# A change to a kernel

A Trainium2 kernel in raw Bass. Each change is traced through the code before it is run; then its result is given, and at the end why.

## The inputs

The reference program's inputs, by name, type and shape:

~~~text
x: float32 [16, 256, 128]
ctx_1024: float32 [16, 64, 128]
L0_attn_gamma: float32 [128]
L0_attn_w_q: float32 [128, 1024]
L0_attn_w_kv: float32 [128, 2048]
L0_attn_null_kv: float32 [16, 4, 64]
L0_attn_q_scale: float32 [64]
L0_attn_k_scale: float32 [64]
L0_attn_w_out: float32 [1024, 128]
L0_xattn_wq: float32 [16, 8, 8]
L0_xattn_bq: float32 [16, 8]
L0_xattn_wk: float32 [16, 8, 8]
L0_xattn_bk: float32 [16, 8]
L0_xattn_wv: float32 [16, 8, 8]
L0_xattn_bv: float32 [16, 8]
L0_xattn_wo: float32 [128, 128]
L0_xattn_bo: float32 [128]
L0_ffn_W1: float32 [8, 512, 128]
L0_ffn_b1: float32 [8, 512]
L0_ffn_W2: float32 [8, 128, 512]
L0_ffn_b2: float32 [8, 128]
~~~

## The kernel

This version passes the check below. Parts that the changes do not touch are left out, as marked.

~~~python
import math
from contextlib import ExitStack
import numpy as np
import concourse.bass as bass
from concourse import mybir
F32 = mybir.dt.float32
F32R = mybir.dt.float32r
ALU = mybir.AluOpType
ACT = mybir.ActivationFunctionType
AX = mybir.AxisListType
P = 128
NB, SEQ = 16, 256
NT = SEQ // P
H, DH = 16, 64
HP = H // 2
HD = H * DH
NULLS = 2
NN = H * NULLS
CTX = 64
XH, XD = 16, 8
XHALF = 8
GROUPS = 8
INTER = 512
OC = INTER // P
# ... lines 25 to 35 left out
XC = 4
# ... lines 37 to 39 left out
class Steps:
    def __init__(self, sem):
        self.sem, self.n, self.offset = sem, 0, 0
    def mark(self, ins):
        ins.then_inc(self.sem, 1)
        self.n += 1
# ... lines 46 to 50 left out
        self.offset, self.before, self.per_turn = i * per_turn, self.n, per_turn
# ... lines 52 to 59 left out
def need(eng, sem, value):
    if not (isinstance(value, int) and value <= 0):
        eng.wait_ge(sem, value)
def program(nc, x, ctxT, gamma, w_q, w_kv, wqT, wvT, wout, nk, nvT, q_scale, k_scale,
            xwq, xwk, xwv, xbq, xbk, xbv, xwoT, xbo, w1b, w2T, b2, ident_in, dist_in, nullbias_in,
            hmask_in, hmask2_in, out):
    with ExitStack() as ctx:
        def sb(name, shape, dt=F32):
            return ctx.enter_context(nc.sbuf_tensor(name, shape, dt))
        def sem(name):
            return ctx.enter_context(nc.semaphore(name))
        psS = [ctx.enter_context(nc.psum_tensor(f"psS{k}", [P, 512], F32)) for k in range(2)]
        psT = [ctx.enter_context(nc.psum_tensor(f"psT{k}", [P, 512], F32)) for k in range(2)]
        psJ = [ctx.enter_context(nc.psum_tensor(f"psJ{k}", [P, 512], F32)) for k in range(2)]
        psY = [ctx.enter_context(nc.psum_tensor(f"psY{k}", [P, 512], F32)) for k in range(2)]
# ... lines 75 to 81 stand in the diff
        kscale = sb("kscale", [P, 1])
        wqk_hi = sb("wqk_hi", [P, 2 * HD], F32R)
# ... lines 84 to 86 left out
        m_hi = sb("m_hi", [P, H * P], F32R)
        m_lo = sb("m_lo", [P, H * P], F32R)
# ... lines 89 to 100 stand in the diff
        w12raw = sb("w12raw", [P, 2, P])
        w12 = sb("w12", [P, 2, P])
        xin = sb("xin", [P, NT, P])
        xn = sb("xn", [P, NT, P])
        xnT_hi = sb("xnT_hi", [P, SEQ], F32R)
        xnT_lo = sb("xnT_lo", [P, SEQ], F32R)
# ... lines 107 to 117 left out
        qT = sb("qT", [P, HP, SEQ])
        kT = sb("kT", [P, HP, SEQ])
# ... lines 120 to 129 left out
        pT = [sb(f"pT{k}", [P, 512]) for k in range(4)]
        r1 = sb("r1", [P, NT, P])
# ... lines 132 to 142 stand in the diff
        xrden = sb("xrden", [P, NT, XH])
        xpT = [sb(f"xpT{k}", [P, 512]) for k in range(2)]
# ... lines 145 to 147 left out
        x2T = sb("x2T", [P, SEQ])
# ... lines 149 to 166 left out
        ctxT_s = xp[0][:].rearrange("p h k -> p (h k)")
# ... lines 168 to 176 left out
        g_loaded = sem("g_loaded")
# ... lines 178 to 185 left out
        kvx_ready = sem("kvx_ready")
# ... lines 187 to 194 left out
        pv_done = sem("pv_done")
        y_ready = sem("y_ready")
# ... lines 197 to 203 stand in the diff
        xpv_done = sem("xpv_done")
        y2_ready = sem("y2_ready")
# ... lines 206 to 218 left out
        rn_ready = sem("rn_ready")
# ... lines 220 to 223 left out
        nulld_ready = sem("nulld_ready")
        rden_ready = sem("rden_ready")
# ... lines 226 to 233 stand in the diff
        y2_added = sem("y2_added")
        x2_ready = sem("x2_ready")
# ... lines 236 to 242 left out
        kvx_copied = sem("kvx_copied")
# ... lines 244 to 252 left out
        pnT_copied = sem("pnT_copied")
        pT_copied_act = sem("pT_copied_act")
# ... lines 255 to 261 stand in the diff
        x2T_copied = sem("x2T_copied")
        qk_normed = sem("qk_normed")
        probs_normed = sem("probs_normed")
# ... lines 265 to 270 stand in the diff
        out_dram = out.rearrange("b (t p) d -> p b t d", p=P)
        w1_dram = w1b.rearrange("g (c p) h -> p g c h", p=P)
        w2_dram = w2T.rearrange("g (c p) h -> p g c h", p=P)
        FIRST = 2
        TURNS = (NB - 2 - FIRST) // 2
        def schedule(eng, iteration, steps=None, per_turn=0):
# ... lines 277 to 285 left out
            for i in range(NB - 2, NB):
# ... lines 287 to 293 left out
        def _(sp):
# ... lines 295 to 300 left out
            sp.dma_start(nkrow[:, 0:DH], nk).then_inc(n_loaded, 16)
            sp.dma_start(nksc[:, 0:DH], q_scale.rearrange("d a -> a d").broadcast_to([NN, DH])).then_inc(n_loaded, 16)
            sp.dma_start(nksc[:, DH:2 * DH], k_scale.rearrange("d a -> a d").broadcast_to([NN, DH])).then_inc(n_loaded, 16)
# ... lines 304 to 307 left out
            for half in range(2):
                sp.dma_start(qks2[half * DH:(half + 1) * DH, 0:1], q_scale).then_inc(s_loaded, 16)
                sp.dma_start(qks2[half * DH:(half + 1) * DH, 1:2], k_scale).then_inc(s_loaded, 16)
# ... lines 311 to 322 stand in the diff
            def ffn_load(g):
# ... lines 324 to 345 left out
            sp.wait_ge(x3_ready, NB - 1)
            sp.dma_start(out_dram[:, NB - 2], x3[:]).then_inc(stored, 16)
            sp.wait_ge(x3_ready, NB)
            sp.dma_start(out_dram[:, NB - 1], x3[:]).then_inc(stored, 16)
            sp.wait_ge(stored, 16 * NB)
        @block.tensor
        def _(pe):
            read = {}
            def take(bank, read_by, value):
                if bank in read:
                    need(pe, *read[bank])
                read[bank] = (read_by, value)
# ... lines 358 to 365 left out
            def merged_nulls():
# ... lines 367 to 369 left out
                for h in list(range(0, H, 2)) + list(range(1, H, 2)):
                    r = slice(DH * (h % 2), DH * (h % 2) + DH)
                    mm = pe.matmul(psT[h % 2][:, NULLS * (h // 2):NULLS * (h // 2 + 1)], wqT_s[r, h // 2, :],
                                   nkT[r, NULLS * h:NULLS * (h + 1)], start=True, stop=True)
                mm.then_inc(wn_ready, 1)
            def merged_values(c):
                if c == 0:
                    pe.wait_ge(vo_loaded, 16 * 2)
                take(f'S{c % 2}', m_split, c + 1)
                for j, h in enumerate(score_heads(0, c)):
                    r = slice(DH * (h % 2), DH * (h % 2) + DH)
                    mm = pe.matmul(psS[c % 2][:, P * j:P * (j + 1)], wvT_s[r, h // 2, :],
                                   wout_s[r, h // 2, :], start=True, stop=True)
                mm.then_inc(m_ready, 1)
            def null_values():
                take('T0', nullv_copied, 1)
                for p in range(HP):
                    mm = pe.matmul(psT[0][0:NN, 0:P], nvT_s[:, p, :], wout_s[:, p, :],
# ... lines 388 to 398 stand in the diff
                for t in range(NT):
                    mm = pe.transpose(psJ[0][:, P * t:P * (t + 1)], xn[:, t, :], ident[:])
                mm.then_inc(xnT_ready, 1)
            def project_qk(n, c):
# ... lines 403 to 407 left out
                if c in QK_ACT:
                    take(f'J{c % 2}', qk_copied_act, chunks_to(QK_ACT, n, c))
                else:
                    take(f'J{c % 2}', qk_copied_dve, chunks_to(QK_DVE, n, c))
                tok, col = slice(P * t, P * (t + 1)), slice(512 * j, 512 * (j + 1))
                split_product(psJ[c % 2][:], xnT_hi[:, tok], xnT_lo[:, tok],
                              wqk_hi[:, col], wqk_lo[:, col]).then_inc(qk_ready, 1)
            def project_nulls(n):
# ... lines 416 to 418 left out
                for t in range(NT):
                    tok = slice(P * t, P * (t + 1))
                    mm = split_product(psJ[0][:, NN * t:NN * (t + 1)], xnT_hi[:, tok], xnT_lo[:, tok],
                                       wn_hi[:], wn_lo[:])
                mm.then_inc(nullraw_ready, 1)
            def project_v(n, c):
# ... lines 425 to 431 left out
                tok, col = slice(P * t, P * (t + 1)), slice(512 * j, 512 * (j + 1))
                split_product(psJ[c % 2][:], xnT_hi[:, tok], xnT_lo[:, tok],
                              m_hi[:, col], m_lo[:, col]).then_inc(v_ready, 1)
            def turn_qk(n, c):
# ... lines 436 to 439 left out
                for j in range(4):
                    col = HD * isk + P * (4 * half + j)
                    mm = pe.transpose(psS[isk][:, P * j:P * (j + 1)], qk[t][:, col:col + P], ident[:])
                mm.then_inc(qkT_ready, 1)
            def scores(b, t, c):
# ... lines 445 to 450 left out
                for j, h in enumerate(score_heads(t, c)):
                    r = slice(DH * (h % 2), DH * (h % 2) + DH)
                    mm = pe.matmul(psS[k][:, keys * j:keys * (j + 1)], qT[r, h // 2, P * t:P * (t + 1)],
                                   kT[r, h // 2, 0:keys], start=True, stop=True)
                mm.then_inc(scores_ready, 1)
# ... lines 456 to 460 left out
            def turn_probs(b, c):
# ... lines 462 to 465 left out
                for j in range(4):
                    blk = 4 * (c - first) + j
                    h, kt = blk // (t + 1), blk % (t + 1)
                    mm = pe.transpose(psT[c % 2][:, P * j:P * (j + 1)], pr[t][:, h, P * kt:P * (kt + 1)], ident[:])
                mm.then_inc(probsT_ready, 1)
            def weigh_values(b, c):
# ... lines 472 to 477 left out
                for j in range(4):
                    blk = 4 * (c - first) + j
                    h, kt = blk // (t + 1), blk % (t + 1)
                    mm = pe.matmul(psY[t][:, 0:P], pT[c % 4][:, P * j:P * (j + 1)], val[:, kt, P * h:P * (h + 1)],
                                   start=(blk == 0), stop=False)
                mm.then_inc(pv_done, 1)
            def turn_nulls(b, t):
                pe.wait_ge(pnn_ready, NT * b + t + 1)
                take('J1', pnT_copied, NT * b + t + 1)
                pe.transpose(psJ[1][0:NN, 0:P], pnn[:, t, :], ident[:]).then_inc(nullT_ready, 1)
            def weigh_nulls(b, t):
                pe.wait_ge(pnT_copied, NT * b + t + 1)
                pe.matmul(psY[t][:, 0:P], pnT[:, t, :], null_v[:], start=False, stop=True).then_inc(y_ready, 1)
            def x1_turn(b):
                pe.wait_ge(x1_ready, b + 1)
                take('J1', x1T_copied, b + 1)
                for t in range(NT):
                    mm = pe.transpose(psJ[1][:, P * t:P * (t + 1)], x1[:, t, :], ident[:])
# ... lines 496 to 526 stand in the diff
                for c in range(OC):
                    mm = pe.matmul(psJ[0][:, 0:P + 1], w2s[:, c, :], w1s[:, c, :], start=(c == 0), stop=(c == OC - 1))
                mm.then_inc(w12raw_ready, 1)
            def turn_ffn(g):
                pe.wait_ge(w12raw_copied, 2 * g + 2)
                take('J1', w12_copied, g + 1)
                for k in range(2):
                    mm = pe.transpose(psJ[1][:, P * k:P * (k + 1)], w12raw[:, k, :], ident[:])
                mm.then_inc(w12_ready, 1)
            def turn_cross_probs(b, k):
                t, half = k // 2, k % 2
                pe.wait_ge(xprobs_normed, NT * b + t + 1)
                if k >= 2:
                    pe.wait_ge(xpT_copied, XC * b + k - 1)
                for j in range(4):
                    p = 4 * half + j
# ... lines 543 to 556 stand in the diff
                for t in range(NT):
                    mm = pe.transpose(psJ[0][:, P * t:P * (t + 1)], x2[:, t, :], ident[:])
                mm.then_inc(x2T_ready, 1)
            def feed_forward(b, g):
# ... lines 561 to 563 left out
                for t in range(NT):
                    mm = pe.matmul(psY[0][:, P * t:P * (t + 1)], x2T[:, P * t:P * (t + 1)], w12[:, 0, :],
                                   start=True, stop=True)
                mm.then_inc(h2_ready, 1)
# ... lines 568 to 587 left out
            def iteration(i, w, g):
# ... lines 589 to 618 left out
                if c:
# ... lines 620 to 642 stand in the diff
                    if k + 2 < PC:
# ... lines 644 to 653 left out
                if c:
                    pe.wait_ge(y_added, NT * i + 1)
                    turn_cross_probs(i - 1, 0)
                    turn_cross_probs(i - 1, 1)
                for k in range(4):
                    if a and k < 3:
# ... lines 660 to 671 stand in the diff
                        turn_qk(i + 1, 2 * k + 1)
# ... lines 673 to 676 left out
                    if a and c and k == 3:
# ... lines 678 to 696 stand in the diff
        def _(dve):
# ... lines 698 to 703 left out
            def ln_begin(name, src, tiles, count):
                for t in tiles:
                    steps.mark(dve.bn_stats(st[name][:, t, :], src[:, t, :]))
                wait_apart(dve_step, steps.value())
                for t in tiles:
                    steps.mark(dve.bn_aggr(mv[name][:, t, :], st[name][:, t, :]))
                steps.wait(dve)
                a, z = tiles[0], tiles[-1] + 1
                dve.tensor_scalar(ve[name][:, a:z], mv[name][:, a:z, 1], EPS, None, ALU.add).then_inc(var_ready[name], 1)
# ... lines 713 to 718 left out
            def ln_end(name, src, dst, tiles, count):
# ... lines 720 to 723 left out
                for t in tiles:
                    last = dve.tensor_scalar(dst[:, t, :], src[:, t, :], mv[name][:, t, 0:1], rs[name][:, t:t + 1],
# ... lines 726 to 729 left out
            def scale_rows():
                dve.wait_ge(s_loaded, 16 * 4)
                dve.scalar_tensor_tensor(out=kscale[:], in0=qks2[:, 0:1], scalar=-ATTN_SCALE * SEED_SCALE,
                                         in1=qks2[:, 1:2], op0=ALU.mult, op1=ALU.mult).then_inc(kscale_ready, 1)
            def split_wqk(c):
                dve.wait_ge(wq_loaded if c < 2 else wk_loaded, 16)
                col = slice(512 * c, 512 * (c + 1))
                steps.mark(dve.tensor_copy(wqk_hi[:, col], wqk_raw[:, col]))
                steps.wait(dve)
                dve.tensor_tensor(wqk_lo[:, col], wqk_raw[:, col], wqk_hi[:, col].bitcast(F32),
                                  ALU.subtract).then_inc(wsplit_ready, 1)
# ... lines 741 to 758 left out
            def split_wn():
# ... lines 760 to 765 left out
                for r in range(2):
                    last = dve.tensor_tensor(lo[:, :, r, :], ps[r], hi[:, :, r, :].bitcast(F32), ALU.subtract)
# ... lines 768 to 816 left out
            def copy_qk(n, c):
                t, j = c // 4, c % 4
                dve.wait_ge(qk_ready, QK_CHUNKS * n + c + 1)
                dve.tensor_copy(qk[t][:, 512 * j:512 * (j + 1)], psJ[c % 2][:]).then_inc(qk_copied_dve, 1)
            def copy_v(n, c):
                dve.wait_ge(v_ready, V_CHUNKS * n + c + 1)
                dve.tensor_copy(val[:, c // 4, 512 * (c % 4):512 * (c % 4) + 512], psJ[c % 2][:]).then_inc(v_copied_dve, 1)
            def copy_qT(n, k):
                t, half = k // 2, k % 2
                dve.wait_ge(qkT_ready, 4 * NT * n + 2 * k + 1)
                dve.tensor_copy(qT[:, 4 * half:4 * half + 4, P * t:P * (t + 1)],
                                psS[0][:].rearrange("p (c k) -> p c k", c=4)).then_inc(qT_copied, 1)
            def mask_scores(b, t, chunks):
                keys = P if t == 0 else SEQ
                for c in chunks:
                    wait_apart(scores_ready, PC * b + (0 if t == 0 else TILE_PC[0]) + c + 1)
                    for j, h in enumerate(score_heads(t, c)):
                        dve.tensor_tensor_reduce(pr[t][:, h, :], psS[c % 2][:, keys * j:keys * (j + 1)],
                                                 alibi[:, h, SEQ - keys:SEQ], 1.0, nullmin[:, t, h:h + 1],
                                                 ALU.add, ALU.min, nmin[:, t, h:h + 1]).then_inc(scores_masked, 1)
            def null_shift(b, t):
                dve.wait_ge(scores_masked, NT * H * b + H * (t + 1))
                dve.tensor_tensor(nulld[:, t, :].rearrange("p (h n) -> p h n", n=NULLS),
                                  nmin[:, t, :].unsqueeze(2).broadcast_to([P, H, NULLS]),
                                  nullneg[:, t, :].rearrange("p (h n) -> p h n", n=NULLS),
                                  ALU.subtract).then_inc(nulld_ready, 1)
            def denominators(b, t):
# ... lines 844 to 848 left out
                dve.tensor_tensor(pnn[:, t, :].rearrange("p (h n) -> p h n", n=NULLS), dparts[:, t, :, 1:1 + NULLS],
                                  rden[:, t, :].unsqueeze(2).broadcast_to([P, H, NULLS]),
                                  ALU.mult).then_inc(pnn_ready, 1)
            def copy_pT(b, c):
                dve.wait_ge(probsT_ready, PC * b + c + 1)
                need(dve, pv_done, PC * b + c - 3)
                dve.tensor_copy(pT[c % 4][:], psT[c % 2][:]).then_inc(pT_copied_dve, 1)
            def add_y(b, t):
# ... lines 857 to 859 left out
                dve.tensor_tensor(r1[:, t, :], psY[t][:, 0:P], xres[:, t, :], ALU.add).then_inc(y_added, 1)
            def ln2_begin(b):
                dve.wait_ge(y_added, NT * (b + 1))
# ... lines 863 to 883 stand in the diff
                dve.wait_ge(xscores_ready, XC * b + k + 1)
                s = psS[half][:].rearrange("p (h k) -> p h k", h=8)
                steps.mark(dve.tensor_reduce(xmax[:, t, hs], s, AX.X, ALU.max))
                steps.wait(dve)
                dve.tensor_tensor(xp[t][:, hs, :], s, xmax[:, t, hs].unsqueeze(2).broadcast_to([P, 8, CTX]),
                                  ALU.subtract).then_inc(xs_sub, 1)
            def cross_denominators(b, t):
                dve.wait_ge(xexp_done, NT * b + t + 1)
                steps.mark(dve.tensor_reduce(xden[:, t, :], xp[t][:], AX.X, ALU.add))
# ... lines 893 to 899 stand in the diff
            def ln3_begin(b):
# ... lines 901 to 904 left out
            def add_h2(b):
                dve.wait_ge(h2_ready, b + 1)
                dve.wait_ge(x2b_ready, b + 1)
                dve.tensor_tensor(r3[:], psY[0][:, 0:SEQ].rearrange("p (t d) -> p t d", t=NT), x2b[:],
                                  ALU.add).then_inc(h2_added, 1)
                dve.wait_ge(h2_added, b + 1)
                ln_begin("ln4", r3, (0, 1), b + 1)
            def ln4_end(b):
                need(dve, stored, 16 * b)
# ... lines 914 to 944 left out
            dve.wait_ge(b_loaded, 16)
# ... lines 946 to 951 stand in the diff
            def iteration(i, w, g):
                d, a, c, e = stages(i)
                need(dve, probsT_ready, PC * (i - 1) + TILE_PC[0])
# ... lines 955 to 961 left out
                need(dve, probsT_ready, PC * i)
# ... lines 963 to 983 left out
                    cross_shift(i - 1, 2)
# ... lines 985 to 992 stand in the diff
                if a:
# ... lines 994 to 1014 left out
                if a:
# ... lines 1016 to 1022 stand in the diff
                    copy_qT(i + 1, 0)
# ... lines 1024 to 1055 left out
        def _(act):
            steps = Steps(act_step)
            act.preload_act_table_set("natural_log_exp_and_others")
            def rsqrt_seed(v, tmp, res, scale):
                steps.mark(act.activation(tmp, v, ACT.Ln, scale=scale))
# ... lines 1061 to 1069 left out
            def make_alibi(heads):
                act.wait_ge(a_loaded, 16)
                for h in heads:
                    act.activation(alibi[:, h, :], dist, ACT.Copy, scale=float(slopes()[h])).then_inc(alibi_ready, 1)
            def copy_nkT():
# ... lines 1075 to 1087 stand in the diff
                act.activation(qk[t][:, 512 * j:512 * (j + 1)], psJ[c % 2][:], ACT.Copy).then_inc(qk_copied_act, 1)
            def square_qk(n, t, half):
                act.wait_ge(qk_copied_act, chunks_to(QK_ACT, n, 4 * t + 2 * half + 1))
                act.wait_ge(qk_copied_dve, chunks_to(QK_DVE, n, 4 * t + 2 * half + 1))
                if half == 0:
                    need(act, ssq_ready, NT * n + t)
                col = slice(HD * half, HD * (half + 1))
                act.activation(sq[:, col], qk[t][:, col], ACT.Square).then_inc(qk_squared, 1)
# ... lines 1096 to 1098 left out
            def copy_nullraw(n):
                act.wait_ge(nullraw_ready, n + 1)
                act.activation(nullraw[:].rearrange("p t n -> p (t n)"), psJ[0][:, 0:NT * NN],
                               ACT.Copy).then_inc(nullraw_copied, 1)
            def copy_v(n, c):
                act.wait_ge(v_ready, V_CHUNKS * n + c + 1)
                act.activation(val[:, c // 4, 512 * (c % 4):512 * (c % 4) + 512], psJ[c % 2][:],
                               ACT.Copy).then_inc(v_copied_act, 1)
# ... lines 1107 to 1112 left out
            def exponentials(b, t, chunks):
                for c in chunks:
                    for j, h in enumerate(score_heads(t, c)):
                        act.wait_ge(scores_masked, NT * H * b + H * t + len(score_heads(t, c)) * c + j + 1)
                        act.activation(pr[t][:, h, :], pr[t][:, h, :], ACT.Exp, bias=nmin[:, t, h:h + 1], scale=-1.0,
# ... lines 1118 to 1122 left out
            def copy_pnT(b, t):
                act.wait_ge(nullT_ready, NT * b + t + 1)
                act.activation(pnT[:, t, :], psJ[1][0:NN, 0:P], ACT.Copy).then_inc(pnT_copied, 1)
            def copy_pT(b, c):
                act.wait_ge(probsT_ready, PC * b + c + 1)
                need(act, pv_done, PC * b + c - 3)
                act.activation(pT[c % 4][:], psT[c % 2][:], ACT.Copy).then_inc(pT_copied_act, 1)
            def copy_x1T(b):
                act.wait_ge(x1T_ready, b + 1)
# ... lines 1132 to 1147 stand in the diff
                act.activation(w12raw[:, 1, :], psJ[0][:, P:P + 1].broadcast_to([P, P]), ACT.Identity,
                               bias=b2s[:]).then_inc(w12raw_copied, 1)
            def copy_w12(g):
                act.wait_ge(w12_ready, g + 1)
# ... lines 1152 to 1158 stand in the diff
                act.activation(x2T[:], psJ[0][:, 0:SEQ], ACT.Copy).then_inc(x2T_copied, 1)
            ln_seed("ln1", (0, 1), 1)
# ... lines 1161 to 1184 left out
            def iteration(i, w, g):
# ... lines 1186 to 1216 left out
                if c:
                    cross_exponentials(i - 1, 1)
# ... lines 1219 to 1227 stand in the diff
                if w:
                    copy_w12raw(g)
# ... lines 1230 to 1250 left out
                if a:
                    copy_v(i + 1, 1)
# ... lines 1253 to 1258 stand in the diff
                if a:
                    copy_kT(i + 1, 0)
# ... lines 1261 to 1272 left out
                if a and c:
                    ln_seed("ln4", (0, 1), i)
# ... lines 1275 to 1287 stand in the diff
        @block.gpsimd
        def _(pool):
            def norm_qk(n, t):
                pool.wait_ge(rn_ready, NT * n + t + 1)
                for k in range(2):
                    v = qk[t][:, HD * k:HD * (k + 1)].rearrange("p (h d) -> p h d", d=DH)
                    pool.tensor_tensor(v, v, rn[:, t, H * k:H * (k + 1)].unsqueeze(2).broadcast_to([P, H, DH]),
                                       ALU.mult).then_inc(qk_normed, 1)
            def norm_probs(b, t):
# ... lines 1297 to 1299 left out
                for c in range(TILE_PC[t]):
                    hs = slice(heads * c, heads * (c + 1))
                    pool.tensor_tensor(pr[t][:, hs, :], pr[t][:, hs, :],
                                       rden[:, t, hs].unsqueeze(2).broadcast_to([P, heads, P * (t + 1)]),
                                       ALU.mult).then_inc(probs_normed, 1)
            def norm_cross(b):
                for t in range(NT):
                    pool.wait_ge(xrden_ready, NT * b + t + 1)
# ... lines 1308 to 1328 stand in the diff
                pool.tensor_tensor(x1b[:], x1[:], bo[:].unsqueeze(1).broadcast_to([P, NT, P]),
                                   ALU.add).then_inc(x1b_ready, 1)
            def x2_plus_bias(b, g):
                pool.wait_ge(x2_ready, b + 1)
                pool.wait_ge(w12_copied, g + 1)
                need(pool, h2_added, b)
                pool.tensor_tensor(x2b[:], x2[:], w12[:, 1:2, :].broadcast_to([P, NT, P]),
                                   ALU.add).then_inc(x2b_ready, 1)
            norm_qk(0, 0)
            norm_qk(0, 1)
            def iteration(i, w, g):
                d, a, c, e = stages(i)
# ... lines 1341 to 1351 left out
            schedule(pool, iteration)
# ... lines 1353 to 1359 stand in the diff
           L0_xattn_bv, L0_xattn_wo, L0_xattn_bo, L0_ffn_W1, L0_ffn_b1, L0_ffn_W2, L0_ffn_b2):
# ... lines 1361 to 1364 left out
    def block_diagonal(w):
        w = np.asarray(w)
        m = np.zeros((P, P), w.dtype)
        for h in range(XH):
            m[XD * h:XD * (h + 1), XD * h:XD * (h + 1)] = w[h].T
        return m
    def halves_twice(m):
        m = m.reshape(m.shape[0], 2, DH)
# ... lines 1373 to 1382 left out
    hmask = (np.arange(P)[:, None] // XD == np.arange(XH)[None, :]).astype(np.float32)
    hmask2 = (np.arange(P)[:, None] % DH // XD == np.arange(XHALF)[None, :]).astype(np.float32)
# ... lines 1385 to 1422 left out
~~~

## The check

Each version is built for the chip and then run in the instruction-level simulator with its race detector on. The run must end, and the outputs must be finite and agree with the reference within bounds. A version can fail by a data race, a semaphore race, a deadlock, NaN or inf, wrong values, a read of memory that it has not written, or a refusal by the build. The simulator fills memory that was never written with NaN and refuses most reads of bytes that still belong to an earlier tile.

## Change 1, to the kernel above

~~~diff
--- before.py
+++ after.py
@@ -75,7 +75,7 @@
         ident = sb("ident", [P, P])
         alibi = sb("alibi", [P, H, SEQ])
         nullbias = sb("nullbias", [P, NT, NN])
-        hmask = sb("hmask", [P, XH])
+        xwide = sb("xwide", [P, XH // 4, 2, 32])
         hmask2 = sb("hmask2", [P, XHALF])
         gam = sb("gam", [P, 1])
         qks2 = sb("qks2", [P, 2])
@@ -89,12 +89,12 @@
         null_v = sb("null_v", [NN, P])
         nkst = sb("nkst", [NN, 8])
         nkT = sb("nkT", [P, NN])
-        xw = sb("xw", [P, 5, P])
-        xb = sb("xb", [P, 5])
+        xw = sb("xw", [P, 3, P])
+        xb = sb("xb", [P, 3])
         xwo = sb("xwo", [P, P])
         bo = sb("bo", [P, P])
-        kTx = sb("kTx", [P, 2, NB * CTX], F32R)
-        vTx = sb("vTx", [P, NB * CTX])
+        kTx = sb("kTx", [P, NB * CTX])
+        vx = sb("vx", [P, NB, P])
         w1s = sb("w1s", [P, OC, P + 1])
         w2s = sb("w2s", [P, OC, P])
         b2s = sb("b2s", [P, 1])
@@ -132,11 +132,10 @@
         x1 = sb("x1", [P, NT, P])
         x1b = sb("x1b", [P, NT, P])
         x1T = sb("x1T", [P, SEQ])
-        xqT_hi = sb("xqT_hi", [P, 2, SEQ], F32R)
-        xqT_lo = sb("xqT_lo", [DH, 2, SEQ], F32R)
-        kexp = sb("kexp", [P, 2, XHALF, CTX], F32R)
-        vexp = sb("vexp", [P, XH, CTX])
-        xv = sb("xv", [P, XH // 2, P])
+        xqT = sb("xqT", [P, SEQ])
+        kexp = sb("kexp", [P, XHALF, CTX])
+        vexp = sb("vexp", [P, XH // 4, 2, 32])
+        xoT = sb("xoT", [P, SEQ])
         xmax = sb("xmax", [P, NT, XH])
         xp = [sb(f"xp{t}", [P, XH, CTX]) for t in range(NT)]
         xden = sb("xden", [P, NT, XH])
@@ -197,7 +196,7 @@
         x1T_ready = sem("x1T_ready")
         xqT_ready = sem("xqT_ready")
         xscores_ready = sem("xscores_ready")
-        xv_ready = sem("xv_ready")
+        xoT_ready = sem("xoT_ready")
         w12raw_ready = sem("w12raw_ready")
         w12_ready = sem("w12_ready")
         xprobsT_ready = sem("xprobsT_ready")
@@ -226,8 +225,6 @@
         pnn_ready = sem("pnn_ready")
         pT_copied_dve = sem("pT_copied_dve")
         y_added = sem("y_added")
-        xqT_split = sem("xqT_split")
-        kx_split = sem("kx_split")
         x1_ready = sem("x1_ready")
         xs_sub = sem("xs_sub")
         xrden_ready = sem("xrden_ready")
@@ -255,7 +252,7 @@
         x1T_copied = sem("x1T_copied")
         xqT_copied = sem("xqT_copied")
         xexp_done = sem("xexp_done")
-        xv_copied = sem("xv_copied")
+        xoT_copied = sem("xoT_copied")
         w12raw_copied = sem("w12raw_copied")
         w12_copied = sem("w12_copied")
         xpT_copied = sem("xpT_copied")
@@ -265,6 +262,7 @@
         xprobs_normed = sem("xprobs_normed")
         kexp_ready = sem("kexp_ready")
         vexp_ready = sem("vexp_ready")
+        xwide_ready = sem("xwide_ready")
         x1b_ready = sem("x1b_ready")
         x2b_ready = sem("x2b_ready")
         x_dram = x.rearrange("b (t p) d -> p b t d", p=P)
@@ -311,12 +309,14 @@
             sp.dma_start(nullbias[:], nullbias_in).then_inc(b_loaded, 16)
             sp.dma_start(xres[:], x_dram[:, 0]).then_inc(xres_loaded, 16)
             sp.dma_start(ctxT_s, ctxT).then_inc(g_loaded, 16)
-            sp.dma_start(hmask[:], hmask_in).then_inc(g_loaded, 16)
             for k, (w, b) in enumerate(((xwq, xbq), (xwk, xbk))):
-                sp.dma_start(xw[:, 2 * k:2 * k + 2, :], w).then_inc(g_loaded, 16)
-                sp.dma_start(xb[:, 2 * k:2 * k + 2], b).then_inc(g_loaded, 16)
-            sp.dma_start(xw[:, 4, :], xwv).then_inc(g_loaded, 16)
-            sp.dma_start(xb[:, 4:5], xbv).then_inc(g_loaded, 16)
+                for half in range(2):
+                    sp.dma_start(xw[:, k, DH * half:DH * (half + 1)], w[:, half, 0:DH]).then_inc(g_loaded, 16)
+                    sp.dma_start(xb[DH * half:DH * (half + 1), k:k + 1],
+                                 b[DH * half:DH * (half + 1), half:half + 1],
+                                 allow_slow_non_contiguous=True).then_inc(g_loaded, 16)
+            sp.dma_start(xw[:, 2, :], xwv).then_inc(g_loaded, 16)
+            sp.dma_start(xb[:, 2:3], xbv).then_inc(g_loaded, 16)
             sp.dma_start(hmask2[:], hmask2_in).then_inc(g_loaded, 16)
             sp.dma_start(xwo[:], xwoT).then_inc(g_loaded, 16)
             sp.dma_start(bo[:], xbo.broadcast_to([P, P])).then_inc(g_loaded, 16)
@@ -388,11 +388,19 @@
                                    start=(p == 0), stop=(p == HP - 1))
                 mm.then_inc(nullv_ready, 1)
             def context_kv():
-                pe.wait_ge(g_loaded, 16 * 11)
-                for k in range(6):
-                    take(f'J{k % 2}', *((kx_split, k + 1) if k < 4 else (kvx_copied, k + 1)))
-                    pe.matmul(psJ[k % 2][:], xw[:, 2 + k // 2, :], ctxT_s[:, 512 * (k % 2):512 * (k % 2) + 512],
+                pe.wait_ge(g_loaded, 16 * 14)
+                for k in range(2):
+                    take(f'J{k}', kvx_copied, k + 1)
+                    pe.matmul(psJ[k][:], xw[:, 1, :], ctxT_s[:, 512 * k:512 * (k + 1)],
                               start=True, stop=True).then_inc(kvx_ready, 1)
+                for k in range(4):
+                    take(f'J{k % 2}', kvx_copied, k + 3)
+                    for j in range(4):
+                        col = slice(CTX * (4 * k + j), CTX * (4 * k + j + 1))
+                        for half in range(2):
+                            mm = pe.matmul(psJ[k % 2][CTX * half:CTX * (half + 1), P * j:P * (j + 1)],
+                                           ctxT_s[:, col], xw[:, 2, :], start=True, stop=True)
+                    mm.then_inc(kvx_ready, 1)
             def xn_turn(n):
                 pe.wait_ge(xn_ready, n + 1)
                 take('J0', xnT_split, n + 1)
@@ -496,31 +504,19 @@
                 mm.then_inc(x1T_ready, 1)
             def cross_q(b):
                 pe.wait_ge(x1T_copied, b + 1)
-                take('J1', xqT_split, b + 1)
+                take('J1', xqT_copied, b + 1)
+                pe.matmul(psJ[1][:, 0:SEQ], xw[:, 0, :], x1T[:], start=True, stop=True).then_inc(xqT_ready, 1)
+            def cross_scores(b, t):
+                if t == 0:
+                    pe.wait_ge(xqT_copied, b + 1)
+                    pe.wait_ge(kexp_ready, b + 1)
                 for half in range(2):
-                    mm = pe.matmul(psJ[1][:, SEQ * half:SEQ * (half + 1)], xw[:, half, :], x1T[:], start=True, stop=True)
-                mm.then_inc(xqT_ready, 1)
-            def cross_scores(b, k):
-                t, half = k // 2, k % 2
-                if k == 0:
-                    pe.wait_ge(xqT_split, b + 1)
-                    pe.wait_ge(kexp_ready, b + 1)
-                take(f'S{half}', xs_sub, XC * b + k + 1)
+                    take(f'S{half}', xs_sub, XC * b + 2 * t + half + 1)
                 tok = slice(P * t, P * (t + 1))
-                pe.matmul(psS[half][:], xqT_hi[:, half, tok],
-                          kexp[:, half, :, :].rearrange("p h k -> p (h k)"), start=True, stop=False)
-                pe.matmul(psS[half][:], xqT_lo[:, half, tok],
-                          kexp[0:DH, half, :, :].rearrange("p h k -> p (h k)"),
-                          start=False, stop=True).then_inc(xscores_ready, 1)
-            def cross_values(b, c):
-                pe.wait_ge(vexp_ready, b + 1)
-                take(f'J{c}', xv_copied, 2 * b + c + 1)
-                for j in range(4):
-                    p = 4 * c + j
-                    mm = pe.matmul(psJ[c][:, P * j:P * (j + 1)],
-                                   vexp[:, 2 * p:2 * p + 2, :].rearrange("p h k -> p (h k)"), xwo[:],
-                                   start=True, stop=True)
-                mm.then_inc(xv_ready, 1)
+                for half in range(2):
+                    r = slice(DH * half, DH * (half + 1))
+                    pe.matmul(psS[half][:], xqT[r, tok], kexp[r, :, :].rearrange("p h k -> p (h k)"),
+                              start=True, stop=True).then_inc(xscores_ready, 1)
             def merge_ffn(g):
                 pe.wait_ge(ffn_loaded, 48 * (g + 1))
                 take('J0', w12raw_copied, 2 * g + 2)
@@ -543,14 +539,22 @@
                     mm = pe.transpose(psT[half][:, P * j:P * (j + 1)],
                                       xp[t][:, 2 * p:2 * p + 2, :].rearrange("p h k -> p (h k)"), ident[:])
                 mm.then_inc(xprobsT_ready, 1)
-            def weigh_cross_values(b, k):
-                t, half = k // 2, k % 2
-                pe.wait_ge(xpT_copied, XC * b + k + 1)
-                for j in range(4):
-                    mm = pe.matmul(psY[0][:, P * t:P * (t + 1)], xpT[half][:, P * j:P * (j + 1)],
-                                   xv[:, 4 * half + j, :], start=(half == 0 and j == 0),
-                                   stop=(half == 1 and j == 3))
+            def weigh_cross_values(b, t):
+                if t == 0:
+                    pe.wait_ge(vexp_ready, b + 1)
+                pe.wait_ge(xpT_copied, XC * b + 2 * t + 2)
+                for r in range(2):
+                    for j in range(XH // 4):
+                        mm = pe.matmul(psY[0][32 * j:32 * (j + 1), SEQ + P * t:SEQ + P * (t + 1)], vexp[:, j, r, :],
+                                       xpT[j // 2][:, P * (2 * (j % 2) + r):P * (2 * (j % 2) + r + 1)],
+                                       start=(r == 0), stop=(r == 1))
                 mm.then_inc(xpv_done, 1)
+            def merge_cross_heads(b):
+                pe.wait_ge(xoT_copied, b + 1)
+                for t in range(NT):
+                    mm = pe.matmul(psY[0][:, P * t:P * (t + 1)], xoT[:, P * t:P * (t + 1)], xwo[:],
+                                   start=True, stop=True)
+                mm.then_inc(y2_ready, 1)
             def x2_turn(b):
                 pe.wait_ge(x2_ready, b + 1)
                 take('J0', x2T_copied, b + 1)
@@ -620,23 +624,15 @@
                     cross_scores(i - 1, 0)
                 if a:
                     project_qk(i + 1, 4)
-                if c:
-                    cross_scores(i - 1, 1)
-                if a:
                     project_qk(i + 1, 5)
                     project_qk(i + 1, 6)
                 if c:
-                    cross_scores(i - 1, 2)
+                    cross_scores(i - 1, 1)
                 if a:
                     project_qk(i + 1, 7)
-                if c:
-                    cross_values(i - 1, 0)
-                    cross_scores(i - 1, 3)
-                else:
+                if not c:
                     context_kv()
                 turn_probs(i, 4)
-                if c:
-                    cross_values(i - 1, 1)
                 turn_probs(i, 5)
                 for k in range(4, PC):
                     weigh_values(i, k)
@@ -660,12 +656,16 @@
                         project_v(i + 1, k)
                     if k == 2:
                         cross_q(i)
-                    if c:
-                        weigh_cross_values(i - 1, k)
-                        if k < 2:
-                            turn_cross_probs(i - 1, k + 2)
+                    if c and k == 0:
+                        weigh_cross_values(i - 1, 0)
+                        turn_cross_probs(i - 1, 2)
+                        turn_cross_probs(i - 1, 3)
+                    if c and k == 1:
+                        weigh_cross_values(i - 1, 1)
                     if k == 1:
                         x1_turn(i)
+                    if c and k == 3:
+                        merge_cross_heads(i - 1)
                 for k in range(4):
                     if a:
                         turn_qk(i + 1, 2 * k)
@@ -678,19 +678,18 @@
                         feed_forward(i - 1, g)
             schedule(pe, iteration)
             b = NB - 1
-            for k in range(XC):
-                cross_scores(b, k)
-            cross_values(b, 0)
+            for t in range(NT):
+                cross_scores(b, t)
             x2_turn(b - 1)
-            cross_values(b, 1)
             feed_forward(b - 1, GROUPS - 1)
             turn_cross_probs(b, 0)
             turn_cross_probs(b, 1)
             pe.wait_ge(h2_added, b)
-            for k in range(4):
-                weigh_cross_values(b, k)
-                if k < 2:
-                    turn_cross_probs(b, k + 2)
+            weigh_cross_values(b, 0)
+            turn_cross_probs(b, 2)
+            turn_cross_probs(b, 3)
+            weigh_cross_values(b, 1)
+            merge_cross_heads(b)
             x2_turn(b)
             feed_forward(b, GROUPS - 1)
         @block.vector
@@ -863,21 +862,13 @@
                 ln_begin("ln2", r1, (0, 1), b + 1)
             def ln2_end(b):
                 ln_end("ln2", r1, x1, (0, 1), b + 1).then_inc(x1_ready, 1)
-            def split_context_k():
-                for k in range(4):
-                    dve.wait_ge(kvx_copied, k + 1)
-                    low = kTx[DH:P, k // 2, 512 * (k % 2):512 * (k % 2) + 512]
-                    dve.scalar_tensor_tensor(out=low, in0=psJ[k % 2][DH:P, :], scalar=xb[DH:P, 2 + k // 2:3 + k // 2],
-                                             in1=low.bitcast(F32), op0=ALU.add, op1=ALU.subtract).then_inc(kx_split, 1)
-            def split_xqT(b):
-                dve.wait_ge(xqT_copied, 2 * (b + 1))
-                for half in range(2):
-                    last = dve.scalar_tensor_tensor(out=xqT_lo[:, half, :], in0=psJ[1][0:DH, SEQ * half:SEQ * (half + 1)],
-                                                    scalar=xb[0:DH, half:half + 1],
-                                                    in1=xqT_hi[0:DH, half, :].bitcast(F32), op0=ALU.add, op1=ALU.subtract)
-                    if half == 0:
-                        steps.mark(last)
-                last.then_inc(xqT_split, 1)
+            def shape_of_pairs():
+                dve.memset(xwide[:], 0.0).then_inc(xwide_ready, 1)
+                dve.wait_ge(xwide_ready, 1)
+                for r in range(2):
+                    for half in range(2):
+                        at = XD * (2 * r + half)
+                        dve.memset(xwide[CTX * half:CTX * (half + 1), :, r, at:at + XD], 1.0).then_inc(xwide_ready, 1)
             def cross_shift(b, k):
                 t, half = k // 2, k % 2
                 hs = slice(8 * half, 8 * half + 8)
@@ -893,7 +884,7 @@
                 steps.wait(dve)
                 dve.reciprocal(xrden[:, t, :], xden[:, t, :]).then_inc(xrden_ready, 1)
             def add_y2(b):
-                dve.wait_ge(xpv_done, XC * (b + 1))
+                dve.wait_ge(y2_ready, b + 1)
                 dve.wait_ge(x1b_ready, b + 1)
                 dve.tensor_tensor(r2[:], psY[0][:, 0:SEQ].rearrange("p (t d) -> p t d", t=NT), x1b[:],
                                   ALU.add).then_inc(y2_added, 1)
@@ -946,6 +937,7 @@
             null_scores(0)
             copy_qT(0, 2)
             copy_qT(0, 3)
+            shape_of_pairs()
             dve.wait_ge(alibi_ready, H)
             ln1_begin(1)
             ln1_end(1)
@@ -985,8 +977,6 @@
                 add_y(i, 0)
                 if c:
                     cross_shift(i - 1, 3)
-                else:
-                    split_context_k()
                 if a:
                     sum_squares(i + 1, 0, 0)
                 copy_pT(i, 6)
@@ -1016,7 +1006,6 @@
                     null_scores(i + 1)
                 if a:
                     copy_v(i + 1, 2)
-                split_xqT(i)
                 if c:
                     add_y2(i - 1)
                 if a:
@@ -1075,13 +1064,15 @@
                 act.wait_ge(nkT_ready, 1)
                 act.activation(nkT[:], psT[0][:, 0:NN], ACT.Copy).then_inc(nkT_copied, 1)
             def context_kv():
-                act.wait_ge(g_loaded, 16 * 11)
-                for k in range(6):
+                act.wait_ge(g_loaded, 16 * 14)
+                for k in range(2):
                     act.wait_ge(kvx_ready, k + 1)
-                    col = slice(512 * (k % 2), 512 * (k % 2) + 512)
-                    dst = kTx[:, k // 2, col] if k < 4 else vTx[:, col]
-                    act.activation(dst, psJ[k % 2][:], ACT.Identity,
-                                   bias=xb[:, 2 + k // 2:3 + k // 2]).then_inc(kvx_copied, 1)
+                    act.activation(kTx[:, 512 * k:512 * (k + 1)], psJ[k][:], ACT.Identity,
+                                   bias=xb[:, 1:2]).then_inc(kvx_copied, 1)
+                for k in range(4):
+                    act.wait_ge(kvx_ready, k + 3)
+                    act.activation(vx[:, 4 * k:4 * k + 4, :].rearrange("p b d -> p (b d)"), psJ[k % 2][:],
+                                   ACT.Copy).then_inc(kvx_copied, 1)
             def copy_qk(n, c):
                 t, j = c // 4, c % 4
                 act.wait_ge(qk_ready, QK_CHUNKS * n + c + 1)
@@ -1132,16 +1123,13 @@
                 act.activation(x1T[:], psJ[1][:, 0:SEQ], ACT.Copy).then_inc(x1T_copied, 1)
             def copy_xqT(b):
                 act.wait_ge(xqT_ready, b + 1)
-                for half in range(2):
-                    act.activation(xqT_hi[:, half, :], psJ[1][:, SEQ * half:SEQ * (half + 1)], ACT.Identity,
-                                   bias=xb[:, half:half + 1]).then_inc(xqT_copied, 1)
+                act.activation(xqT[:], psJ[1][:, 0:SEQ], ACT.Identity, bias=xb[:, 0:1]).then_inc(xqT_copied, 1)
             def cross_exponentials(b, t):
                 act.wait_ge(xs_sub, XC * b + 2 * (t + 1))
                 act.activation(xp[t][:], xp[t][:], ACT.Exp, scale=float(XD) ** -0.5).then_inc(xexp_done, 1)
-            def copy_xv(b, c):
-                act.wait_ge(xv_ready, 2 * b + c + 1)
-                act.activation(xv[:, 4 * c:4 * c + 4, :].rearrange("p c d -> p (c d)"), psJ[c][:],
-                               ACT.Copy).then_inc(xv_copied, 1)
+            def copy_xoT(b):
+                act.wait_ge(xpv_done, NT * (b + 1))
+                act.activation(xoT[:], psY[0][:, SEQ:2 * SEQ], ACT.Identity, bias=xb[:, 2:3]).then_inc(xoT_copied, 1)
             def copy_w12raw(g):
                 act.wait_ge(w12raw_ready, g + 1)
                 act.activation(w12raw[:, 0, :], psJ[0][:, 0:P], ACT.Copy).then_inc(w12raw_copied, 1)
@@ -1152,7 +1140,7 @@
                 act.activation(w12[:].rearrange("p a d -> p (a d)"), psJ[1][:, 0:2 * P], ACT.Copy).then_inc(w12_copied, 1)
             def copy_xpT(b, k):
                 act.wait_ge(xprobsT_ready, XC * b + k + 1)
-                need(act, xpv_done, XC * b + k - 1)
+                need(act, xpv_done, NT * b + k // 2)
                 act.activation(xpT[k % 2][:], psT[k % 2][:], ACT.Copy).then_inc(xpT_copied, 1)
             def copy_x2T(b):
                 act.wait_ge(x2T_ready, b + 1)
@@ -1219,9 +1207,6 @@
                 copy_pT(i, 5)
                 if a:
                     square_qk(i + 1, 0, 1)
-                if c:
-                    copy_xv(i - 1, 0)
-                    copy_xv(i - 1, 1)
                 copy_pT(i, 7)
                 if a:
                     copy_nullraw(i + 1)
@@ -1253,6 +1238,8 @@
                 if c:
                     copy_xpT(i - 1, 3)
                 copy_x1T(i)
+                if c:
+                    copy_xoT(i - 1)
                 copy_xqT(i)
                 if d:
                     ln_seed("ln1", (0, 1), i + 3)
@@ -1275,13 +1262,12 @@
             schedule(act, iteration, steps, ACT_STEPS_A_TURN)
             b = NB - 1
             cross_exponentials(b, 0)
-            copy_xv(b, 0)
             copy_x2T(b - 1)
-            copy_xv(b, 1)
             cross_exponentials(b, 1)
             ln_seed("ln4", (0, 1), b)
             for k in range(XC):
                 copy_xpT(b, k)
+            copy_xoT(b)
             ln_seed("ln3", (0, 1), NB)
             copy_x2T(b)
             ln_seed("ln4", (0, 1), NB)
@@ -1308,21 +1294,21 @@
                     pool.tensor_tensor(xp[t][:], xp[t][:], xrden[:, t, :].unsqueeze(2).broadcast_to([P, XH, CTX]),
                                        ALU.mult).then_inc(xprobs_normed, 1)
             def spread_context(b):
-                mask = hmask[:].unsqueeze(2).broadcast_to([P, XH, CTX])
                 if isinstance(b, int):
-                    col = slice(CTX * b, CTX * (b + 1))
+                    col, row = slice(CTX * b, CTX * (b + 1)), slice(b, b + 1)
                 else:
-                    col = bass.ds(CTX * b, CTX)
+                    col, row = bass.ds(CTX * b, CTX), bass.ds(b, 1)
                 if isinstance(b, int) and b == 0:
-                    pool.wait_ge(kx_split, 4)
                     pool.wait_ge(kvx_copied, 6)
+                    pool.wait_ge(xwide_ready, 5)
                 need(pool, xscores_ready, XC * b)
-                pool.tensor_tensor(kexp[:], hmask2[:].unsqueeze(1).unsqueeze(3).broadcast_to([P, 2, XHALF, CTX]),
-                                   kTx[:, :, col].bitcast(F32).unsqueeze(2).broadcast_to([P, 2, XHALF, CTX]),
+                pool.tensor_tensor(kexp[:], hmask2[:].unsqueeze(2).broadcast_to([P, XHALF, CTX]),
+                                   kTx[:, col].unsqueeze(1).broadcast_to([P, XHALF, CTX]),
                                    ALU.mult).then_inc(kexp_ready, 1)
-                need(pool, xv_ready, 2 * b)
-                pool.tensor_tensor(vexp[:], mask, vTx[:, col].unsqueeze(1).broadcast_to([P, XH, CTX]),
-                                   ALU.mult).then_inc(vexp_ready, 1)
+                need(pool, xpv_done, NT * b)
+                pool.tensor_tensor(vexp[:], xwide[:],
+                                   vx[:, row, :].rearrange("p o (j f) -> p (o j) f", f=32).unsqueeze(2)
+                                   .broadcast_to([P, XH // 4, 2, 32]), ALU.mult).then_inc(vexp_ready, 1)
             def x1_plus_bias(b):
                 pool.wait_ge(x1_ready, b + 1)
                 need(pool, y2_added, b)
@@ -1353,7 +1339,7 @@
             x2_plus_bias(NB - 2, GROUPS - 1)
             norm_cross(NB - 1)
             x2_plus_bias(NB - 1, GROUPS - 1)
-DVE_STEPS_A_TURN = 106
+DVE_STEPS_A_TURN = 104
 ACT_STEPS_A_TURN = 12
 def kernel(x, ctx_1024, L0_attn_gamma, L0_attn_w_q, L0_attn_w_kv, L0_attn_null_kv, L0_attn_q_scale,
            L0_attn_k_scale, L0_attn_w_out, L0_xattn_wq, L0_xattn_bq, L0_xattn_wk, L0_xattn_bk, L0_xattn_wv,
~~~

### Trace

1. Hunks in order.
- Buffers: `hmask`, `xqT_hi`, `xqT_lo`, `vTx`, `xv` go. `xwide`, `vx`, `xqT`, `xoT` come. `xw`, `xb`, `kTx`, `kexp`, `vexp` shrink.
- Semaphores: `xv_*`, `xqT_split`, `kx_split` go. `xoT_ready`, `xoT_copied`, `xwide_ready` come, and `y2_ready` gains an increment.
- SP: `g_loaded` DMAs for weights and biases are split by half.
- PE: `context_kv`, `cross_q`, `cross_scores` (both halves per call), `weigh_cross_values` (into psY[0] columns 256:512), new `merge_cross_heads`, and the iteration and tail order.
- DVE: two splits go, `shape_of_pairs` comes, `add_y2` waits on `y2_ready`.
- ACT: `context_kv`, `copy_xqT`, `copy_xoT`, and the `xpv_done` count in `copy_xpT`.
- Pool: `spread_context`. Constant: 106 to 104.

2. Does `g_loaded` reach 16 * 14? Context gives 1, the double loop 2*2*2 = 8, `xwv` and `xbv` 2, then `hmask2`, `xwo`, `bo`: 14. PE and ACT both wait for the full count, so no partial count is relied on. The source `w[:, half, 0:DH]` takes the first copy that `halves_twice` makes, by its name and its reshape to (rows, 2, DH); its remaining lines are left out. `xb` rows 64:128 take column 1, giving head-dims 64..127 on partitions 64..127, which matches `xw[:, k, 64:128]`.

3. `context_kv`. PE k=0,1 write J0, J1 and ACT copies them as `kvx_copied` 1, 2. The second loop takes J0 after 1, J1 after 2, J0 after 3, J1 after 4, and records 3..6. Six `kvx_ready` increments meet ACT waits 1, 2, 3..6. Each V bank is filled for both partition halves and four 128-column blocks, so the `psJ[k % 2][:]` read is entirely written. Every matmul there is a single start/stop group, so a later `start` clearing bits harms no sum. Outputs at partitions 0 and 64 are legal column positions with M=64. `vx[64*half + tok, 4k+j, :]` holds batch 4k+j in both halves.
`ctxT_s` aliases `xp[0]`. Its first overwrite, `cross_shift(0, 0)`, waits on `xscores_ready`, from matmuls issued after `context_kv`; the Trainium skill (the TensorE page) states that matmuls complete in program order. Closed.

4. Query and scores. `xqT` is [128, 256] with the bias on its own rows. `kexp[p, h, k]` is masked by `p % 64 // 8 == h`, so rows 64*half.. carry heads 8*half + h. `xqT[r, tok]` is K=64, M=128, and `kexp[r]` is N=512, one bank. Halves go to different banks psS[0], psS[1], so the two row tiles never share one. Each call adds 2 to `xscores_ready`, 4 a batch, matching `XC * b + k + 1` and Pool's `XC * b`. The recorded `xs_sub` values 4b+2t+half+1 equal the old k numbering. Overwriting `xqT` by `copy_xqT(i)` waits on `xqT_ready` i+1, issued after `cross_scores(i-1)` on PE.

5. Can taking S1 earlier stall PE? At t=0 PE now needs S1 free before `project_qk(i + 1, 4)`, and at t=1 needs `cross_shift(i-1, 1)` before `project_qk(i + 1, 7)`. A cycle would need DVE or ACT to wait for those later projections before the last mask or the second shift. The DVE lines between 963 and 983 are left out; the printed ones show `cross_shift(i - 1, 2)` before `add_y(i, 0)` and nothing of this sort. Open, with no printed line making a cycle.

6. Head packing of values. `xpT[half]` block j holds pair p = 4*half + j, partitions 64*(head parity) + key. For j=3, r=1: `xpT[1]`, block 2*1+1 = 3, pair 7 = heads 14, 15. The output goes to psY[0][96:128]; `xwide` row halves place columns 16r + 8*half, so heads 14, 15 land on rows 112.. and 120... For j=0, r=0: pair 0, rows 0..15. `vexp` is [128, 32] and the moving operand [128, 128], legal.
Bits: the Trainium skill (the PSUM page) gives the zero region as bank times the written quadrants. With r outer, each quadrant gets its `start` at r=0 and accumulates at r=1; the `start` of quadrant 1 does not touch quadrant 0. For t=1 the `start` clears bits of t=0's finished columns, keeping data.

7. psY[0] between engines. `pe.wait_ge(y_added, NT * i + 1)` precedes the cross turns and so the weighing. ACT reads columns 256:512 after `xpv_done` 2(b+1); PE next touches the bank after `xoT_copied`. DVE reads after `y2_ready`, and feed-forward depends on x2, hence on that read. The tail waits for `h2_added` before weighing. The collision question closes.

8. `copy_xpT` counts: k=0,1 need 2b, k=2,3 need 2b+1. PE weighs t=0 before turning 2 and 3, so 2b+1 arrives. `weigh_cross_values(b, 1)` needs `xpT_copied` 4b+4; ACT does `copy_xpT(i-1, 3)` before `copy_x1T(i)`. Then `copy_xoT(i-1)` has its input before `x1_turn`, and `copy_xqT` follows `cross_q` at k=2; merge at k=3 needs `xoT_copied`, already produced. `add_y2` sits where it did, with no cycle visible. Adding the V bias after weighting is exact because the probabilities sum to 1.

9. `shape_of_pairs`: one full memset, a wait for 1, four disjoint memsets, total 5; Pool waits 5. In `vexp`, `vx[:, row, :]` becomes [128, 4, 32], then repeats over r: shapes agree with `xwide`. SBUF shrinks overall. `split_xqT` marked one step an iteration, two a turn: 106 - 2 = 104.

10. Pool's `need(pool, xpv_done, NT * b)`. Formerly `xv_ready`, 2b, came before `turn_probs(i, 4)`; now the wait is met only at PE's k=1 in iteration b. That needs `norm_cross(b-1)` and both `norm_probs(b, t)`, all Pool work. If `spread_context(i)` stood ahead of `norm_cross(i-1)`, Pool would wait on itself. The body at lines 1341 to 1351 is left out. Its result is consumed only in the next iteration, and `norm_cross` is wanted in this one, so nothing printed sets up the cycle. In batch 0 the value is 0 and the wait is skipped.

11. Weighing. Counts, head packing, bits and bank sharing all close. What stays open is order on left-out lines: Pool's `spread_context` position and DVE's order around S1, where a fault would be a deadlock. The riskiest new access is the quadrant accumulation in psY[0] beside ACT's read, closed by `act.wait_ge(xpv_done, NT * (b + 1))` before the read and by `pe.wait_ge(xoT_copied, b + 1)` before PE's next write. The forecast is a pass, with deadlock as the main alternative.

Verdict before the run: it passes the check (chance of passing: 73 in 100).

### Result

The version passed the check. It also gave the right result on a Trainium2 chip.

## Why change 1 passed

A near version failed with a data race:

~~~text
RaceCondition: Serialization hazard (Pool instruction with Q7 core 0 writing SBUF partitions 64-79 then Pool instruction with Q7 core 4 writing SBUF partitions 64-79): the earlier instruction is Pool instruction #9 and engine Pool is only synchronized with Pool instructions through #5 when the current instruction issues; two Q7 cores both reading, or both writing, the same 16 SBUF partitions at the same time can corrupt data and hang the Pool engine (seen on trn2 hardware). Make the Pool engine wait for the earlier instruction's completion before it issues the current one.
Earlier instruction:
[cut]
~~~

From that version to this one:

~~~diff
--- before.py
+++ after.py
@@ -863,4 +863,11 @@
             def ln2_end(b):
                 ln_end("ln2", r1, x1, (0, 1), b + 1).then_inc(x1_ready, 1)
+            def shape_of_pairs():
+                dve.memset(xwide[:], 0.0).then_inc(xwide_ready, 1)
+                dve.wait_ge(xwide_ready, 1)
+                for r in range(2):
+                    for half in range(2):
+                        at = XD * (2 * r + half)
+                        dve.memset(xwide[CTX * half:CTX * (half + 1), :, r, at:at + XD], 1.0).then_inc(xwide_ready, 1)
             def cross_shift(b, k):
                 t, half = k // 2, k % 2
@@ -931,4 +938,5 @@
             copy_qT(0, 2)
             copy_qT(0, 3)
+            shape_of_pairs()
             dve.wait_ge(alibi_ready, H)
             ln1_begin(1)
@@ -1286,11 +1294,4 @@
                     pool.tensor_tensor(xp[t][:], xp[t][:], xrden[:, t, :].unsqueeze(2).broadcast_to([P, XH, CTX]),
                                        ALU.mult).then_inc(xprobs_normed, 1)
-            def shape_of_pairs():
-                pool.memset(xwide[:], 0.0).then_inc(xwide_ready, 1)
-                pool.wait_ge(xwide_ready, 1)
-                for r in range(2):
-                    for half in range(2):
-                        at = XD * (2 * r + half)
-                        pool.memset(xwide[CTX * half:CTX * (half + 1), :, r, at:at + XD], 1.0).then_inc(xwide_ready, 1)
             def spread_context(b):
                 if isinstance(b, int):
@@ -1320,5 +1321,4 @@
                 pool.tensor_tensor(x2b[:], x2[:], w12[:, 1:2, :].broadcast_to([P, NT, P]),
                                    ALU.add).then_inc(x2b_ready, 1)
-            shape_of_pairs()
             norm_qk(0, 0)
             norm_qk(0, 1)
~~~

The riskiest place is the building of `xwide`. `shape_of_pairs` zeroes all 128 partitions, then sets ones through slices that start at partition 0 or 64.

In the near version Pool did this. Counted from the operand's start, the partition-64 memset has core 0 on partitions 64-79; a 128-partition instruction has core 4 there. The message names exactly these writers, with Pool synchronized only through #5 when the earlier instruction is #9. The pair is likely the last memset and the first `norm_qk(0, 0)` multiply. `pool.wait_ge(xwide_ready, 1)` covered only the zeroing, and `pool.wait_ge(rn_ready, NT * n + t + 1)` does not name the memsets' semaphore. The two write different tensors, so the conflict is over shared partitions, not bytes.

The deciding rule is the message's: two Q7 cores must not write the same 16 partitions at once. The GPSIMD page adds that consecutive Pool instructions are no barrier between cores.

Here `dve.memset` does the work. `dve.wait_ge(xwide_ready, 1)` orders the zeroing before the ones. The four slices are disjoint, and `pool.wait_ge(xwide_ready, 5)` covers all five increments before `vexp` reads `xwide`. No partition-64 Pool write is left in the printed Pool code.

The trace in hindsight. Step 9 decided it for `xwide`: one memset, a wait, four more, and a Pool wait for 5. It did not look at which engine runs shifted slices, the near version's fault.

Step 10 is false in "Formerly `xv_ready`, 2b, came before `turn_probs(i, 4)`": only `cross_values(i - 1, 0)` came before it; the second increment followed it, before `turn_probs(i, 5)`.

Step 8's "already produced" is false as an order: nothing finishes `copy_xoT` before PE reaches k=3; `pe.wait_ge(xoT_copied, b + 1)` makes PE wait.

Steps 5 and 10 rested on left-out DVE and Pool lines. The pass settles their deadlock doubts, and the right result on the chip agrees. Step 2 read `halves_twice` partly from its name.

To carry over. When Pool instructions work on slices that start at different partitions, count the Q7 cores from each start, and check that Pool waits for the earlier instruction wherever another core takes the same 16 partitions, even for different tensors.
